# A change to a kernel

A Trainium2 kernel in raw Bass. Each change is traced through the code before it is run; then its result is given, and at the end why.

## The inputs

The reference program's inputs, by name, type and shape:

~~~text
x: float32 [32, 64, 256]
ctx_768: float32 [32, 1601, 192]
mask_BxS2_bk0: bool [32, 1601]
mask_BxS2_bf1: bool [32, 1601]
L0_xattn_ln_x_g: float32 [192]
L0_xattn_ln_x_b: float32 [192]
L0_xattn_ln_l_g: float32 [256]
L0_xattn_ln_l_b: float32 [256]
L0_xattn_qn_g: float32 [64]
L0_xattn_kn_g: float32 [64]
L0_xattn_Wq: float32 [256, 256]
L0_xattn_Wkv: float32 [512, 192]
L0_xattn_Wlkv: float32 [512, 256]
L0_xattn_Wo: float32 [256, 256]
L0_xattn_bo: float32 [256]
L0_attn_Wq: float32 [256, 256]
L0_attn_bq: float32 [256]
L0_attn_Wk: float32 [256, 256]
L0_attn_bk: float32 [256]
L0_attn_Wv: float32 [256, 256]
L0_attn_bv: float32 [256]
L0_attn_Wg: float32 [256, 256]
L0_attn_bg: float32 [256]
L0_attn_Wo: float32 [256, 256]
L0_attn_bo: float32 [256]
L0_ffn_w1: float32 [1024, 256]
L0_ffn_conv_w: float32 [1024, 1, 3]
L0_ffn_conv_b: float32 [1024]
L0_ffn_w2: float32 [256, 1024]
L1_xattn_Wq: float32 [256, 256]
L1_xattn_Wk: float32 [192, 256]
L1_xattn_Wv: float32 [192, 256]
L1_xattn_Wo: float32 [256, 256]
L1_attn_Wqk: float32 [256, 128]
L1_attn_bqk: float32 [128]
L1_attn_gamma: float32 [2, 128]
L1_attn_beta: float32 [2, 128]
L1_attn_Wv: float32 [256, 256]
L1_attn_bv: float32 [256]
L1_attn_rel_emb: float32 [32, 1]
L1_ffn_wg: float32 [256, 8]
L1_ffn_W1: float32 [8, 256, 1024]
L1_ffn_b1: float32 [8, 1024]
L1_ffn_W2: float32 [8, 1024, 256]
L1_ffn_b2: float32 [8, 256]
~~~

## The kernel

This version passes the check below. Parts that the changes do not touch are left out, as marked.

~~~python
import numpy as np
import concourse.bass as bass
from concourse import mybir
from contextlib import ExitStack
from itertools import zip_longest
F32 = mybir.dt.float32
F32R = mybir.dt.float32r
BF16 = mybir.dt.bfloat16
U8 = mybir.dt.uint8
U32 = mybir.dt.uint32
I32 = mybir.dt.int32
ALU = mybir.AluOpType
# ... lines 13 to 20 left out
def nth(batch, per_batch, k):
    return batch * per_batch + (k + 1)
class Chain:
    def __init__(self, engine, sem):
        self.engine, self.sem, self.before, self.base, self.k = engine, sem, 0, 0, 0
# ... lines 26 to 36 left out
def wait_apart(engine):
    engine.nop(nofuse=True)
# ... lines 39 to 43 left out
class Memory:
# ... lines 45 to 47 left out
    def sbuf(self, name, shape, dtype=F32):
        return self.ctx.enter_context(self.nc.sbuf_tensor(f"{self.stage}_{name}", shape, dtype))
    def psum(self, name, shape, dtype=F32):
        return self.ctx.enter_context(self.nc.psum_tensor(f"{self.stage}_{name}", shape, dtype))
    def sem(self, name):
        if name not in self.sems:
            self.sems[name] = self.nc.alloc_semaphore(f"{self.stage}_{name}")
        return self.sems[name]
# ... lines 56 to 62 left out
class Stream:
    def __init__(self, m, number):
        self.m, self.number = m, number
    def sbuf(self, name, shape, dtype=F32):
        return self.m.sbuf(f"{name}{self.number}", shape, dtype)
    def psum(self, name, shape, dtype=F32):
        return self.m.psum(f"{name}{self.number}", shape, dtype)
    def sem(self, name):
        return self.m.sem(f"{name}{self.number}")
# ... lines 72 to 110 left out
def by_token(nc, out, xT, w, halves=2):
# ... lines 112 to 115 left out
def by_dim(nc, out, xT, w, halves=2):
# ... lines 117 to 124 left out
def latent_projections(nc, consts, x, ln_g, ln_b, qn_g, kn_g, WqT, WlkvT, qT, klT, vl):
    N, D = x.shape
    GT = GROUP * TOK
    with ExitStack() as ctx:
        m = Memory(nc, ctx, "lp")
        sem = m.sem
# ... lines 131 to 191 left out
        def _(act):
            load_exp_and_ln(nc)
            act.wait_ge(sem("const_in"), 112)
            def work(b, r):
# ... lines 196 to 212 left out
                nc.scalar.activation(b.rn[:], b.rn[:], ACT.Exp, scale=-0.5).then_inc(b.sem("rn"), 1)
                yield
                act.wait_ge(b.sem("qT_ps"), r + 1)
                nc.scalar.activation(b.qkT[:, 0], b.pT[:], ACT.Copy).then_inc(b.sem("qT"), 1)
# ... lines 217 to 282 left out
KEYS = 124
CHUNKS = [(0, 4), (4, 3), (7, 3), (10, 3)]
NKT = 13
def latent_cross_attention(nc, consts, ctx_x, ctxT, mask, g, b, WkvT, qT, klT, vl, oT):
    NB, S2, DC = ctx_x.shape
    H = DC // 2
    PAD = NKT * KEYS
    LAST = S2 - (NKT - 1) * KEYS
    L = qT.shape[1] // NB
# ... lines 292 to 294 left out
    with ExitStack() as ctx:
        m = Memory(nc, ctx, "xa")
        sem = m.sem
# ... lines 298 to 338 left out
        augk = m.sbuf("augk", [96, 2, PAD + L], BF16)
        augq = m.sbuf("augq", [96, 256], BF16)
        maxes = m.sbuf("maxes", [128, 2, 2, 5])
        most = m.sbuf("most", [128, 2])
        neghi = m.sbuf("neghi", [128, 2], BF16)
        negmax = m.sbuf("negmax", [128, 2, 65])
        junk = m.sbuf("junk", [128, 2, 4 * KEYS], BF16)
        P = m.sbuf("P", [128, 2, 512])
# ... lines 347 to 351 left out
        ring = [m.psum(f"ring{k}", [128, 512]) for k in range(4)]
        sc = [m.psum(f"sc{k}", [128, 512]) for k in range(2)]
# ... lines 354 to 368 left out
        for kind, c in ROUNDS:
# ... lines 370 to 385 left out
        PLACE = {f[0]: n for n, f in enumerate(FILLS) if f}
# ... lines 387 to 416 left out
        def upto(engine, name, value):
            if not (isinstance(value, int) and value <= 0):
                engine.wait_ge(sem(name), value)
# ... lines 420 to 424 left out
        def _(sp):
# ... lines 426 to 476 left out
            def step(kind, c, n, s):
# ... lines 478 to 481 left out
                if kind == "PV" and c in (1, 3, 4, 6):
                    if there(n + 3):
                        sp.wait_ge(sem("pv"), nth(n, 7, c))
# ... lines 485 to 497 left out
        def _(pool):
# ... lines 499 to 501 left out
            nc.gpsimd.memset(bwide[:], 0.0).then_inc(sem("set"), 1)
# ... lines 503 to 508 left out
            nc.gpsimd.memset(negmax[:], 0.0).then_inc(sem("set"), 1)
            pool.wait_ge(sem("set"), 2)
            nc.gpsimd.memset(augk[0:1, :, :], 1.0)
            nc.gpsimd.memset(negmax[:, :, 64:65], 1.0).then_inc(sem("set"), 1)
            pool.wait_ge(sem("set"), 3)
            nc.gpsimd.memset(augk[32:33, :, :], 1.0).then_inc(sem("set"), 1)
            pool.wait_ge(sem("set"), 4)
            def step(kind, c, n, s):
                p, t = s % 2, s % DEEP
                if kind == "Q":
                    pool.wait_ge(sem("small_in"), 80 * (n + 1))
                    if not early(n, 2):
                        pool.wait_ge(sem("pv"), (n - 1) * 7)
# ... lines 522 to 527 left out
                    nc.gpsimd.tensor_scalar(augk[64:65, p, 0:PAD], mask8[64:65, t, :], -1.0, -MASKED, ALU.add, ALU.mult).then_inc(sem("augk"), 1)
                    pool.wait_ge(sem("augk"), nth(n, 1, 0))
# ... lines 530 to 546 left out
        def _(act):
            load_exp_and_ln(nc)
            act.wait_ge(sem("set"), 2)
            nc.scalar.activation(sig[:].rearrange("p t n -> p (t n)"), zero[:], ACT.Copy)
            nc.scalar.activation(wls[64:96, :], zero[64:96, 0:256], ACT.Copy).then_inc(sem("cleared"), 1)
# ... lines 552 to 554 left out
            nc.scalar.activation(bh[64:67, :], wk[64:67, 2, :], ACT.Copy).then_inc(sem("wh"), 1)
            act.wait_ge(sem("set"), 4)
            def step(kind, c, n, s):
# ... lines 558 to 560 left out
                if kind == "YA":
# ... lines 562 to 567 left out
                    nc.scalar.activation(raw[0:KEYS, t, t0:t0 + nt, DC], lnv[0:KEYS, t0:t0 + nt], ACT.Exp, scale=0.5).then_inc(sem("sigma"), 1)
                    act.wait_ge(sem("sigma"), nth(n, 4, c))
                    nc.scalar.activation(sig[0:KEYS, t0:t0 + nt, 64:67:2],
                                         raw[0:KEYS, t, t0:t0 + nt, DC].unsqueeze(2).to_broadcast([KEYS, nt, 2]), ACT.Copy).then_inc(sem("sighi"), 1)
                if kind == "SE":
# ... lines 573 to 576 left out
                    nc.scalar.activation(xhs[64:96, k0:k0 + W], ring[f % 4][64:96, 0:W], ACT.Copy).then_inc(sem("srow"), 1)
                if kind == "X":
# ... lines 579 to 581 left out
                    nc.scalar.activation(xh[:, k0:k0 + W], xTr[:, 0, k0:k0 + W], ACT.Copy).then_inc(sem("xhi"), 1)
# ... lines 583 to 596 left out
                if kind == "R":
# ... lines 598 to 601 left out
                    nc.scalar.activation(r, r, ACT.Exp, scale=-0.5).then_inc(sem("krn0"), 1)
                if kind == "KT":
                    for h in range(2):
                        f = PLACE["KT", c, h]
                        act.wait_ge(sem("kT_ps"), nth(n, 8, 2 * c + h))
                        if h == 0 and c == 0 and not early(n, 2):
                            act.wait_ge(sem("pv"), (n - 1) * 7)
                        nc.scalar.activation(kT[:, p, h, k0:k0 + W], ring[f % 4][:, 0:W], ACT.Copy).then_inc(sem("kT_out"), 1)
                if kind == "M":
# ... lines 611 to 613 left out
                    nc.scalar.activation(augq[0:65, :], ring[f % 4][0:65, 0:256], ACT.Copy).then_inc(sem("augq"), 1)
                if kind == "B":
                    act.wait_ge(sem("s_ps"), nth(n, 7, c))
# ... lines 617 to 625 left out
                    i.then_inc(sem("exped"), 1)
# ... lines 627 to 633 left out
                if kind == "F2":
# ... lines 635 to 638 left out
                    nc.scalar.activation(o_sb[:, p], ring[f % 4][:, 0:256].rearrange("p (o q) -> p o q", o=2), ACT.Copy).then_inc(sem("o_sb"), 1)
            schedule(step, act)
        @block.tensor
        def _(pe):
# ... lines 643 to 665 left out
            def step(kind, c, n, s):
# ... lines 667 to 669 left out
                if kind == "ST":
                    pe.wait_ge(sem("siglo"), nth(n, 4, c))
                    bank = room((kind, c, 0), n)
# ... lines 673 to 675 left out
                if kind == "K":
# ... lines 677 to 679 left out
                    for h2 in range(2):
                        bank = room((kind, c, h2), n)
                        for t in range(2 * h2, min(nt, 2 * h2 + 2)):
                            keys = slice(k0 + t * KEYS, k0 + (t + 1) * KEYS)
# ... lines 684 to 690 left out
                if kind == "KT":
                    pe.wait_ge(sem("khat"), nth(n, 4, c))
                    for o in range(2):
                        bank = room((kind, c, o), n)
# ... lines 695 to 698 left out
                if kind == "A":
                    pe.wait_ge(sem("kTr"), nth(n, 4, c))
                    pe.wait_ge(sem("q_r"), nth(n, 1, 0))
                    for o in range(2):
                        bank = room((kind, c, o), n)
                        nc.tensor.matmul(bank[:, 0:W], qblkr[:, p, o, :], kTr[:, c % 2, o, 0:W], start=True, stop=True).then_inc(sem("a_ps"), 1)
                if kind == "AL":
                    bank = room((kind, c, 0), n)
# ... lines 707 to 709 left out
                if kind == "M":
                    pe.wait_ge(sem("negmax"), nth(n, 1, 0))
                    bank = room((kind, c, 0), n)
# ... lines 713 to 715 left out
                if kind == "B":
                    s_ = sc[(c + p) % 2]
                    if c == 0:
                        pe.wait_ge(sem("augq"), nth(n, 1, 0))
                        pe.wait_ge(sem("augk"), nth(n, 1, 0))
# ... lines 721 to 730 left out
                    i.then_inc(sem("s_ps"), 1)
                if kind == "PV":
                    pe.wait_ge(sem("exped"), nth(n, 7, c))
# ... lines 734 to 745 left out
                    i.then_inc(sem("pv"), 1)
                if kind == "F1":
                    pe.wait_ge(sem("accn"), nth(n, 1, 0))
                    bank = room((kind, c, 0), n)
# ... lines 750 to 754 left out
                if kind == "F2":
                    pe.wait_ge(sem("accT"), nth(n, 1, 0))
                    bank = room((kind, c, 0), n)
# ... lines 758 to 765 left out
        def _(dve):
# ... lines 767 to 769 left out
            dve.wait_ge(sem("set"), 1)
# ... lines 771 to 777 left out
            v.tensor_copy(wf[H:H + 1, 1, :], sc[0][H:H + 1, :]).then_inc(sem("wf"), 1)
# ... lines 779 to 786 left out
            def step(kind, c, n, s):
# ... lines 788 to 801 left out
                if kind == "YB":
                    dve.wait_ge(sem("sighi"), nth(n, 4, c))
                    if not early(n, DEEP):
                        dve.wait_ge(sem("exped"), (n - 2) * 7)
                    v.tensor_scalar(nlr[0:KEYS, t3, t0:t0 + nt], lnv[0:KEYS, t0:t0 + nt], -0.5, None, ALU.mult)
                    v.tensor_tensor(sig[0:KEYS, t0:t0 + nt, 65], raw[0:KEYS, t3, t0:t0 + nt, DC], sig[0:KEYS, t0:t0 + nt, 64].bitcast(F32),
                                    ALU.subtract).then_inc(sem("siglo"), 1)
                if kind == "X":
# ... lines 810 to 813 left out
                    v.tensor_tensor(xhl[64:128, cols], xTr[0:64, 1, cols], xhl[0:64, cols].bitcast(F32), ALU.subtract).then_inc(sem("xlo"), 1)
# ... lines 815 to 828 left out
                if kind == "A":
                    if c == 0:
                        dve.wait_ge(sem("mbias"), nth(n, 1, 0))
                    for o in range(2):
# ... lines 833 to 836 left out
                        v.tensor_tensor_reduce(out=junk[:, o, 0:W], in0=ring[f % 4][:, 0:W], in1=mbias[:, p, k0:k0 + W],
                                               scale=1.0, scalar=-3.0e38, op0=ALU.add, op1=ALU.max,
                                               accum_out=maxes[:, p, o, c:c + 1]).then_inc(sem("maxed"), 1)
                if kind == "AL":
                    f = PLACE["AL", 0, 0]
                    dve.wait_ge(sem("a_ps"), nth(n, 9, 8))
                    v.tensor_reduce(maxes[:, p, :, 4], ring[f % 4][:, 0:128].rearrange("p (o k) -> p o k", o=2),
                                    AX.X, ALU.max).then_inc(sem("maxed"), 1)
                if kind == "mred":
                    dve.wait_ge(sem("maxed"), nth(n, 9, 8))
# ... lines 847 to 850 left out
                    v.scalar_tensor_tensor(out=negmax[:, :, 32], in0=most[:], scalar=-1.0, in1=neghi[:], op0=ALU.mult, op1=ALU.subtract).then_inc(sem("negmax"), 1)
                if kind == "F0":
                    dve.wait_ge(sem("pv"), nth(n, 7, 6))
# ... lines 854 to 877 left out
def gated_attention_and_ffn(nc, consts, x, oT, W, x2, q3T):
    N, D = x.shape
    GT = GROUP * TOK
    S = 64
# ... lines 882 to 885 left out
    with ExitStack() as ctx:
        m = Memory(nc, ctx, "gf")
        sem = m.sem
# ... lines 889 to 891 left out
        rows = m.sbuf("rows", [128, TOK])
# ... lines 893 to 1012 left out
        def _(pool):
            nc.gpsimd.memset(rows[:], 0.0).then_inc(sem("zero"), 1)
            nc.gpsimd.memset(mhalf[:], -0.5)
            nc.gpsimd.memset(ones[:], 1.0)
            nc.gpsimd.memset(padded[:], 0.0).then_inc(sem("set"), 1)
            pool.wait_ge(sem("zero"), 1)
            wait_apart(pool)
            nc.gpsimd.memset(rows[0:1], 1.0).then_inc(sem("row0"), 1)
            pool.wait_ge(sem("row0"), 1)
            wait_apart(pool)
            nc.gpsimd.memset(rows[32:33], 1.0).then_inc(sem("row0"), 1)
            pool.wait_ge(sem("row0"), 2)
            pool.wait_ge(sem("first_in"), FIRST)
            pool.wait_ge(sem("set"), 1)
# ... lines 1027 to 1041 left out
        def _(act):
            act.wait_ge(sem("first_in"), FIRST)
            nc.scalar.activation(identb[:], ident[:], ACT.Copy).then_inc(sem("identb"), 1)
            nc.scalar.activation(bhl[:], braw[:], ACT.Copy).then_inc(sem("bhi"), 1)
            act.wait_ge(sem("row0"), 2)
            nc.scalar.activation(rowsr[:], rows[:], ACT.Copy).then_inc(sem("rowsr"), 1)
            def attention(g):
                yield 7.5
                act.wait_ge(sem("lT_ps"), 2 * g + 1)
                nc.scalar.activation(lT[:], dim(pB), ACT.Copy).then_inc(sem("lT"), 1)
# ... lines 1052 to 1065 left out
                nc.scalar.activation(vb[:], tok(pA), ACT.Copy).then_inc(sem("vb"), 1)
# ... lines 1067 to 1071 left out
                nc.scalar.activation(lT[:], dim(pB), ACT.Copy, scale=0.5).then_inc(sem("lT"), 1)
            def ffn(g):
                if g == 0:
# ... lines 1075 to 1077 left out
                    nc.scalar.activation(h2r[:], w2[:], ACT.Abs, accum_out=wsum[:, 1:2]).then_inc(sem("wsum"), 1)
                yield 1
                act.wait_ge(sem("s_ps"), 2 * g + 1)
                if g:
                    act.wait_ge(sem("hs"), g * NF)
                nc.scalar.activation(srow[:], pH[:, 0:GT], ACT.Copy).then_inc(sem("srow"), 1)
                yield 1.8
                act.wait_ge(sem("xqT_ps"), g + 1)
                nc.scalar.activation(xqT[:], pE[:, 0:GT].bitcast(BF16).rearrange("p (k n) -> p k n", k=2), ACT.Copy).then_inc(sem("xqT"), 1)
# ... lines 1087 to 1100 left out
                act.wait_ge(sem("s_ps"), 2 * g + 2)
                nc.scalar.activation(srow2[:], pF[:, 0:GT], ACT.Copy).then_inc(sem("srow2"), 1)
                yield 35
                act.wait_ge(sem("l2_ps"), g + 1)
                nc.scalar.activation(lT2[:], dim(pG), ACT.Copy).then_inc(sem("lT2"), 1)
# ... lines 1106 to 1109 left out
                nc.scalar.activation(q3[:, g % 2], dim(pG), ACT.Copy, scale=0.25).then_inc(sem("q3"), 1)
            groups(attention, ffn)
        @block.tensor
        def _(pe):
# ... lines 1114 to 1162 left out
            def ffn(g):
                if g == 0:
                    yield -28
                    pe.wait_ge(sem("set"), 1)
# ... lines 1167 to 1173 left out
                i.then_inc(sem("s_ps"), 1)
# ... lines 1175 to 1202 left out
                i.then_inc(sem("s_ps"), 1)
# ... lines 1204 to 1221 left out
        def _(dve):
# ... lines 1223 to 1225 left out
            dve.wait_ge(sem("set"), 1)
            dve.wait_ge(sem("bhi"), 1)
            chain.step(v.tensor_tensor(blo[32:64], braw[32:64], bhl[32:64].bitcast(F32), ALU.subtract))
# ... lines 1229 to 1238 left out
            def normed(b, tag, X, Y, r):
                dve.wait_ge(sem(tag + "_rstd"), r)
                newton_rsqrt(chain, v, b.rstd[:], b.var[:], b.tmp[:])
                for t in range(GROUP):
                    i = v.tensor_scalar(Y[:, t, :], X[:, t, :], b.moments[:, t, 0:1], b.rstd[:, t:t + 1], ALU.subtract, ALU.mult)
                i.then_inc(sem(tag + "_norm"), 1)
            def attention(g):
# ... lines 1246 to 1287 left out
                if g >= 2:
                    dve.wait_ge(sem("s_ps"), 2 * (g - 1))
# ... lines 1290 to 1296 left out
                v.tensor_scalar(xq[:, g % 2], ln[:], ROUND, None, ALU.subtract).then_inc(sem("xq"), 1)
            def ffn(g):
                X = x1[:, g % 2]
                if g == 0:
# ... lines 1301 to 1306 left out
                    for k, (w, wq) in enumerate(((w1, w1q), (w2, w2q))):
                        yield -20 + 8 * k
                        chain.step(v.tensor_scalar(scr, w[:].rearrange("p a b -> p (a b)"), wscale[:, k:k + 1], ROUND, ALU.mult, ALU.add))
                        chain.step(v.tensor_scalar(scr, scr, ROUND, 1.0, ALU.subtract, ALU.min))
# ... lines 1311 to 1343 left out
                for f in range(0, NF, 2):
# ... lines 1345 to 1352 left out
                    v.tensor_scalar(h2q[:, f:f + 2], h2r[:, f:f + 2], ROUND, ROUND, ALU.add, ALU.subtract).then_inc(sem("h2q"), 1)
# ... lines 1354 to 1365 left out
def wide_cross_attention(nc, consts, ctxT, mask, Wkv, qT, oT):
    NB, DC, S2 = ctxT.shape
    H = DC // 2
    W2 = S2 + S2 % 2
    LAST = S2 - (NKT - 1) * KEYS
    L = qT.shape[1] // NB
# ... lines 1372 to 1377 stand in the diff
        sem = m.sem
        ident = m.sbuf("ident", [128, 128])
        raw = m.sbuf("raw", [128, 2, W2])
# ... lines 1381 to 1384 left out
        khi = m.sbuf("khi", [128, 2, 2, W2], F32R)
        klo = m.sbuf("klo", [128, 2, 2, W2], F32R)
        val = m.sbuf("val", [128, 2, NKT, NH, VW])
        qf = m.sbuf("qf", [128, 2, 4 * L])
        qhi = m.sbuf("qhi", [128, 2, 2, 4 * L], F32R)
        qlo = m.sbuf("qlo", [128, 2, 2, 4 * L], F32R)
        mask8 = m.sbuf("mask8", [128, W2], U8)
        some = m.sbuf("some", [128, 2])
        count = m.sbuf("count", [128, 1])
# ... lines 1394 to 1404 stand in the diff
        accs = m.sbuf("accs", [128, 256])
# ... lines 1406 to 1412 stand in the diff
                  ("A", 5), ("B", 4), ("A", 6), ("B", 5), ("A", 7), ("X", 3), ("V1", 0), ("V0", 1), ("PV", 3), ("PV", 4),
                  ("A", 8), ("B", 6), ("A", 9), ("B", 7), ("A", 10), ("Sn", 0), ("K", 3), ("V1", 1), ("Qn", 0), ("PV", 5), ("PV", 6),
                  ("A", 11), ("B", 8), ("A", 12), ("B", 9), ("Xn", 0), ("Sn", 1), ("V0", 2), ("V1", 2), ("PV", 7), ("PV", 8),
                  ("A", 13), ("B", 10), ("A", 14), ("B", 11), ("A", 15), ("Sn", 2), ("V0", 3), ("V1", 3), ("mred", 0), ("PV", 9), ("PV", 10),
                  ("B", 12), ("Q1n", 0), ("Xn", 1), ("Kn", 0), ("M", 0), ("PV", 11), ("PV", 12), ("F0", 0)]
        OF_B = ("B", "PV", "F0")
# ... lines 1419 to 1421 left out
        for kind, c in ROUNDS[turn:] + ROUNDS[:turn]:
# ... lines 1423 to 1428 left out
            elif kind == "A":
                FILLS += [((kind, c, o), "maxed", 32, 2 * c + o, 0) for o in range(2)]
            elif kind == "M":
                FILLS += [((kind, c, 0), "augq", 1, 0, -1)]
            elif kind == "F1":
                FILLS += [((kind, c, 0), "lden", 1, 0, -2)]
        while len(FILLS) % len(ring):
            FILLS.append(None)
        PLACE = {f[0]: n for n, f in enumerate(FILLS) if f}
# ... lines 1438 to 1471 left out
        def pbuf(c, p):
            return PBUF[NKT * p + c]
        def back(c, p):
            t = NKT * p + c
            return next(d for d in range(1, 2 * NKT) if PBUF[t - d] == PBUF[t])
        def first(n, *more):
            return isinstance(n, int) and n == 0 and all(more)
# ... lines 1479 to 1487 stand in the diff
            sp.dma_start(ident[:], consts["ident"]).then_inc(sem("const_in"), 16)
            sp.dma_start(sel[:], consts["sel"]).then_inc(sem("const_in"), 16)
            for rows, k, dims in ((slice(0, 128), 0, slice(0, 128)), (slice(0, 64), 1, slice(128, 192)),
                                  (slice(64, 128), 1, slice(0, 64)), (slice(0, 128), 2, slice(64, 192))):
                sp.dma_start(w_raw[rows, k, :], Wkv[dims, :]).then_inc(sem("const_in"), 16)
            sp.wait_ge(sem("zeroed"), 1)
            def load_ctx(c, n):
                k0, w = columns(c)
                w = min(w, S2 - k0)
                for k, (d0, d1) in enumerate(((0, 128), (128, DC))):
# ... lines 1498 to 1509 left out
            def step(kind, c, n, p):
# ... lines 1511 to 1515 left out
                if kind == "L":
                    sp.wait_ge(sem("xlo"), nth(n - 1, 4, c))
                    wait_apart(sp)
# ... lines 1519 to 1525 stand in the diff
                    sp.wait_ge(sem("o_sb"), nth(n, 1, 0))
                    dst = oT[:, bass.ds(n * L, L)].rearrange("(g j d) i -> j d g i", j=4, d=16)
                    for j in range(4):
# ... lines 1529 to 1534 left out
        def _(pool):
            nc.gpsimd.memset(raw[:], 0.0)
            nc.gpsimd.memset(mask8[:], 0)
            nc.gpsimd.memset(qf[:], 0.0).then_inc(sem("zeroed"), 1)
# ... lines 1539 to 1552 stand in the diff
                    wait_apart(pool)
                    nc.gpsimd.tensor_scalar(some[:, 0:1], count[:], 1.0, None, ALU.min)
                    nc.gpsimd.tensor_scalar(some[:, 1:2], count[:], 1.0, -MASKED, ALU.min, ALU.mult).then_inc(sem("some"), 1)
                    pool.wait_ge(sem("some"), nth(n, 1, 0))
                    if not (isinstance(n, int) and n < 2):
                        pool.wait_ge(sem("maxed"), (n - 1) * 32)
                    wait_apart(pool)
# ... lines 1560 to 1570 stand in the diff
        def _(act):
# ... lines 1572 to 1578 stand in the diff
                    act.wait_ge(sem(f"raw_in{c}"), (n + 1) * 32)
                    if not first(n):
                        act.wait_ge(sem("v_ps"), nth(n - 1, 8, 2 * c + 1))
                    nc.scalar.activation(xst[:, 0, k0:k0 + w], raw[:, 0, k0:k0 + w], ACT.Copy)
                    nc.scalar.activation(xst[0:64, 1, k0:k0 + w], raw[0:64, 1, k0:k0 + w], ACT.Copy).then_inc(sem("xhi"), 1)
                if kind == "K":
                    k0, w = columns(c)
                    for o in range(2):
# ... lines 1587 to 1593 stand in the diff
                    if not first(n):
                        act.wait_ge(sem("some"), n)
                    nc.scalar.activation(mcopy[:], mask8[:], ACT.Copy, accum_out=count[:]).then_inc(sem("counted"), 1)
# ... lines 1597 to 1610 stand in the diff
                    f = PLACE["V", c, h]
                    act.wait_ge(sem("v_ps"), nth(n, 8, 2 * c + h))
                    if h == 0 and c == 0 and not (isinstance(n, int) and n < 2):
                        act.wait_ge(sem("pv"), (n - 1) * NKT)
                    t = t0 + 2 * h
                    nk = min(2, nt - 2 * h)
# ... lines 1617 to 1627 stand in the diff
                        act.wait_ge(sem("o_sb"), n)
                    nc.scalar.activation(accs[:], acc[:], ACT.Copy).then_inc(sem("accs"), 1)
                if kind == "F1":
                    f = PLACE["F1", 0, 0]
                    act.wait_ge(sem("den_ps"), nth(n, 1, 0))
                    nc.scalar.activation(den[:], ring[f % 3][:, 0:256], ACT.Ln).then_inc(sem("lden"), 1)
                    act.wait_ge(sem("lden"), nth(n, 1, 0))
                    nc.scalar.activation(den[:], den[:], ACT.Exp, scale=-1.0).then_inc(sem("rden"), 1)
            schedule(step, act)
        @block.tensor
        def _(pe):
            pe.wait_ge(sem("const_in"), 96)
            pe.wait_ge(sem("wlo"), 1)
            def room(key, n):
# ... lines 1642 to 1652 left out
                upto(pe, name, nth(b + off, per, j))
                return ring[f % 3]
            def project(out, x, w, by_key):
                for k, (a, part) in enumerate(((0, whi), (0, wlo), (1, whi), (1, wlo), (2, whi))):
# ... lines 1657 to 1659 left out
            def step(kind, c, n, p):
                if kind == "K":
                    k0, w = columns(c)
                    pe.wait_ge(sem("xlo"), nth(n, 4, c))
                    for o in range(2):
                        bank = room((kind, c, o), n)
                        i = project(bank[:, 0:w], slice(k0, k0 + w), slice(128 * o, 128 * o + 128), False)
                        i.then_inc(sem("k_ps"), 1)
                if kind in ("V0", "V1"):
# ... lines 1669 to 1671 left out
                    bank = room(("V", c, h), n)
                    for k in range(min(2, nt - 2 * h)):
                        t = t0 + 2 * h + k
                        w = KEYS if t < NKT - 1 else LAST
                        i = project(bank[0:w, 256 * k:256 * k + 256], slice(t * KEYS, t * KEYS + w), slice(256, 512), True)
                    i.then_inc(sem("v_ps"), 1)
                if kind == "A":
                    k0, w = columns(c // 4)
                    o, s = c % 4 // 2, c % 2
# ... lines 1681 to 1715 stand in the diff
                    if c == 0:
                        pe.wait_ge(sem("val"), nth(n, 8, 7))
                        if first(n):
# ... lines 1719 to 1721 left out
                    for h in range(NH):
                        j, g = h % 4, h // 4
                        i = nc.tensor.matmul(acc[32 * j:32 * j + VW, 64 * g:64 * g + 64], val[0:w, p, c, h, :],
                                             P[0:w, pbuf(c, p), place(h):place(h) + 64], start=c == 0 and g == 0, stop=c == NKT - 1, skip_group_check=True)
                    i.then_inc(sem("pv"), 1)
                if kind == "F1":
                    pe.wait_ge(sem("accs"), nth(n, 1, 0))
                    if isinstance(n, int) and n >= NB - 2:
                        for name, per in (("maxed", 32), ("val", 8), ("klo", 8), ("augq", 1)):
                            pe.wait_ge(sem(name), per * NB)
                        pe.wait_ge(sem("lden"), n)
                        bank = ring[PLACE["F1", 0, 0] % 3]
                    else:
                        bank = room((kind, c, 0), n)
                    nc.tensor.matmul(bank[:, 0:256], sel[:], accs[:], start=True, stop=True).then_inc(sem("den_ps"), 1)
            schedule(step, pe)
        @block.vector
        def _(dve):
            v = nc.vector
            chain = Chain(dve, sem("dve"))
# ... lines 1742 to 1748 stand in the diff
                    dve.wait_ge(sem("xhi"), nth(n, 4, c))
                    cols = slice(k0, k0 + w)
                    hi = [xst[:, k, cols].bitcast(F32) for k in range(2)]
                    v.tensor_tensor(xst[64:128, 1, cols], raw[0:64, 0, cols], hi[0][0:64], ALU.subtract)
                    v.tensor_tensor(xst[0:64, 2, cols], raw[64:128, 0, cols], hi[0][64:128], ALU.subtract)
                    v.tensor_tensor(xst[64:128, 2, cols], raw[0:64, 1, cols], hi[1][0:64], ALU.subtract).then_inc(sem("xlo"), 1)
                if kind == "K":
                    k0, w = columns(c)
                    for o in range(2):
                        f = PLACE["K", c, o]
                        dve.wait_ge(sem("khi"), nth(n, 8, 2 * c + o))
                        v.tensor_tensor(klo[:, p, o, k0:k0 + w], ring[f % 3][:, 0:w],
                                        khi[:, p, o, k0:k0 + w].bitcast(F32), ALU.subtract).then_inc(sem("klo"), 1)
                if kind == "Q2":
                    dve.wait_ge(sem("qhi"), nth(n, 1, 0))
# ... lines 1764 to 1769 stand in the diff
                        f = PLACE["A", c, k]
                        dve.wait_ge(sem("a_ps"), nth(n, 32, 2 * c + k))
                        if not first(n, c == 0):
                            dve.wait_ge(sem("maxed"), nth(n, 32, 2 * c + k - 2))
# ... lines 1774 to 1789 stand in the diff
                        dve.wait_ge(sem(f"o_out{p}"), 32 * n - 32 * p)
                    v.tensor_tensor(o_sb[:, p, :], accs[:], den[:], ALU.mult).then_inc(sem("o_sb"), 1)
            schedule(step, dve, chain, 2 * STEADY)
# ... lines 1793 to 1798 left out
def laplacian_attention_and_router(nc, consts, x2, oT, W, x4, xn, logits, buf):
    N, D = x2.shape
    GT = GROUP * TOK
    S = 64
    R = N // (2 * GT)
    E = W["wg"].shape[1]
    with ExitStack() as ctx:
        m = Memory(nc, ctx, "la")
        sem = m.sem
        ident = m.sbuf("ident", [128, 128])
        half = m.sbuf("half", [128, 128])
# ... lines 1810 to 1822 left out
        for b in streams:
# ... lines 1824 to 1841 left out
            b.pA, b.pB, b.pC, b.pD = (b.psum(f"p{k}", [128, 512]) for k in "ABCD")
# ... lines 1843 to 1848 left out
        def halves(w):
            return w.rearrange("(k p) n -> p k n", p=128)
        loads = [(ident[:], consts["ident"]), (half[:], consts["half"]), (buckets[:], consts["buckets"]), (rel[:], W["rel"].partition_broadcast(128)),
                 (wo[:], halves(W["Wo3"])), (wqk[:], halves(W["Wqk"])), (wv[:], halves(W["Wv4"])), (wg[:], halves(W["wg"])),
# ... lines 1853 to 1896 left out
        def _(act):
            act.wait_ge(sem("const_in"), NL)
            def work(b, r):
# ... lines 1900 to 1904 left out
                nc.scalar.activation(b.lT[:], dim(b.pB), ACT.Copy).then_inc(b.sem("lT"), 1)
# ... lines 1906 to 1917 left out
                nc.scalar.activation(b.lT[:], dim(b.pB), ACT.Copy).then_inc(b.sem("lT"), 1)
# ... lines 1919 to 1921 left out
                nc.scalar.activation(b.lg[:], b.pD[:, 0:GROUP * E].rearrange("p (t e) -> p t e", e=E), ACT.Copy).then_inc(b.sem("lg"), 1)
# ... lines 1923 to 1963 left out
        def _(dve):
# ... lines 1965 to 1975 left out
            def work(b, r):
# ... lines 1977 to 2008 left out
                v.scalar_tensor_tensor(out=b.attn[:], in0=b.num[:], scalar=1.0, in1=half[:].unsqueeze(1).to_broadcast([128, GROUP, 128]), op0=ALU.add, op1=ALU.mult).then_inc(b.sem("attn"), 1)
# ... lines 2010 to 2022 left out
def routed_experts(nc, consts, x4, xn, logits, W, buf, ybuf, out):
    N, D = x4.shape
# ... lines 2025 to 2031 left out
    NW = 6
    assert TE * ROWS == CAP
    with ExitStack() as ctx:
        m = Memory(nc, ctx, "ex")
        sem = m.sem
        ident = m.sbuf("ident", [128, 128])
        upto = m.sbuf("upto", [128, 128])
# ... lines 2039 to 2065 left out
        pX = m.psum("pX", [128, 2, 512])
        pH = m.psum("pH", [128, 4, 512])
        pY = m.psum("pY", [128, 2, 512])
# ... lines 2069 to 2071 left out
        def weights_in(sp, e):
            at, s = e % NW, sem(f"w_in{e % NW}")
            sp.dma_start(w1[:, at], W["W1"][e].rearrange("(k p) n -> p k n", p=128)).then_inc(s, 16)
            sp.dma_start(w2[:, at], W["W2"][e].rearrange("(k p) n -> p k n", p=128)).then_inc(s, 16)
            sp.dma_start(b2[:, at], W["b2"][e].partition_broadcast(128)).then_inc(s, 16)
# ... lines 2077 to 2080 left out
        def _(sp):
            sp.dma_start(lg[:], logits.rearrange("(t p) e -> p t e", p=TOK)).then_inc(sem("lg_in"), 16)
            for dst, src in ((ident[:], consts["ident"]), (upto[:], consts["upto"]), (order[:], consts["order"]), (b1[:], W["b1"])):
# ... lines 2084 to 2109 left out
        def _(act):
            act.wait_ge(sem("shifted"), 1)
            nc.scalar.activation(ex[:], ex[:], ACT.Exp).then_inc(sem("exp"), 1)
            act.wait_ge(sem("const_in"), 64)
            def expert(e, par):
                act.wait_ge(sem("xT_ps"), e + 1)
                nc.scalar.activation(xeT[:, par], pX[:, :, 0:CAP], ACT.Copy).then_inc(sem("xT"), 1)
# ... lines 2117 to 2124 left out
        def _(pe):
            pe.wait_ge(sem("const_in"), 64)
            pe.wait_ge(sem("oh"), 1)
            pe.wait_ge(sem("set"), 1)
            flat = oh[:].rearrange("p t e -> p (t e)")
            nc.tensor.matmul(pH[:, 0, 0:NT * E], ones[:], flat, start=True, stop=True)
            nc.tensor.matmul(pH[:, 1, 0:NT * E], upto[:], flat, start=True, stop=True).then_inc(sem("rank_ps"), 1)
            pe.wait_ge(sem("ranked"), 1)
            def expert(e):
                i, par, at = e // 2, e % 2, e % NW
# ... lines 2135 to 2156 left out
        def _(pool):
            nc.gpsimd.memset(ones[:], 1.0).then_inc(sem("set"), 1)
# ... lines 2159 to 2170 left out
        def _(dve):
# ... lines 2172 to 2177 left out
            v.tensor_tensor(ex[:], lg[:], wide(mx[:]), ALU.subtract).then_inc(sem("shifted"), 1)
# ... lines 2179 to 2210 left out
            def expert(e):
                i, par, at = e // 2, e % 2, e % NW
# ... lines 2213 to 2217 left out
                v.tensor_tensor(ye[:, par, 2], pY[0:ROWS, 1, 0:D], b2[0:ROWS, at], ALU.add).then_inc(sem("ye"), 1)
# ... lines 2219 to 2227 left out
def relative_buckets(seq_len, buckets=32, max_distance=128):
    at = np.arange(seq_len)
# ... lines 2230 to 2248 left out
def perceiver(nc, a, out):
    N, D = a["x"].shape
# ... lines 2251 to 2253 left out
        return nc.dram_tensor(name, shape, F32, kind="Internal").ap()
# ... lines 2255 to 2264 left out
def layout(i):
    x, ctx = i["x"], i["ctx_768"]
    B, S, D = x.shape
    F = i["L0_ffn_w1"].shape[0]
    E = i["L1_ffn_b1"].shape[0]
    def halves(v):
# ... lines 2271 to 2291 left out
def kernel(**inputs):
# ... lines 2293 to 2295 left out
    B, S, D = given["x"].shape
# ... lines 2297 to 2303 left out
~~~

## The check

Each version is built for the chip and then run in the instruction-level simulator with its race detector on. The run must end, and the outputs must be finite and agree with the reference within bounds. A version can fail by a data race, a semaphore race, a deadlock, NaN or inf, wrong values, a read of memory that it has not written, or a refusal by the build. The simulator fills memory that was never written with NaN and refuses most reads of bytes that still belong to an earlier tile.

## Change 1, to the kernel above

~~~diff
--- before.py
+++ after.py
@@ -1372,6 +1372,7 @@
     NP = 8
     NH = 16
     VW = 17
+    NPAIR = (NKT + 1) // 2
     STEADY = 14
     with ExitStack() as ctx:
         m = Memory(nc, ctx, "xb")
@@ -1394,11 +1395,11 @@
         mcopy = m.sbuf("mcopy", [128, W2], BF16)
         mbias = m.sbuf("mbias", [128, 2, W2], BF16)
         augk = m.sbuf("augk", [128, 2, W2], BF16)
-        augq = m.sbuf("augq", [128, 2, 512], BF16)
+        augq = m.sbuf("augq", [128, 2, 256], BF16)
         maxes = m.sbuf("maxes", [128, 2, NP, 4])
         most = m.sbuf("most", [128, NP])
         neghi = m.sbuf("neghi", [128, NP], BF16)
-        negmax = m.sbuf("negmax", [128, 4, 128])
+        negmax = m.sbuf("negmax", [128, 2, 128])
         junk = m.sbuf("junk", [128, 2, 4 * KEYS], BF16)
         P = m.sbuf("P", [128, 4, 1024])
         sel = m.sbuf("sel", [128, 128])
@@ -1406,7 +1407,7 @@
         den = m.sbuf("den", [128, 256])
         o_sb = m.sbuf("o_sb", [128, 2, 256])
         ring = [m.psum(f"ring{k}", [128, 512]) for k in range(3)]
-        sc = [m.psum(f"sc{k}", [128, 1024]) for k in range(2)]
+        sc = m.psum("sc", [128, 4, 512])
         acc = m.psum("acc", [128, 256])
         ROUNDS = [("Ln", 0), ("Ln", 1), ("A", 0), ("B", 0), ("A", 1), ("B", 1), ("A", 2), ("X", 2), ("K", 1), ("F1", 0), ("PV", 0),
                   ("A", 3), ("B", 2), ("A", 4), ("B", 3), ("S", 3), ("K", 2), ("V0", 0), ("F2", 0), ("Q2", 0), ("PV", 1), ("PV", 2),
@@ -1479,9 +1480,13 @@
         def upto(engine, name, value):
             if not (isinstance(value, int) and value <= 0):
                 engine.wait_ge(sem(name), value)
+        def strip(k, s):
+            return 2 * k + s
+        def rows(r):
+            return slice(32 * r, 32 * r + 32)
         def place(h):
             g, j = h // 4, h % 4
-            return 512 * (g % 2) + 256 * (g // 2) + 64 * j
+            return 256 * strip(g % 2, j // 2) + 128 * (g // 2) + 64 * (j % 2)
         block = ctx.enter_context(nc.Block())
         @block.sync
         def _(sp):
@@ -1519,7 +1524,8 @@
                     load_ctx(c, n)
                 if kind == "Q2" and not last:
                     sp.wait_ge(sem("qlo"), nth(n, 1, 0))
-                    sp.wait_ge(sem("augk"), nth(n, 2, 1))
+                    wait_apart(sp)
+                    sp.wait_ge(sem("augk"), nth(n, 4, 3))
                     wait_apart(sp)
                     load_small(n + 1)
                 if kind == "F2":
@@ -1539,14 +1545,12 @@
             nc.gpsimd.memset(augk[:], 0.0)
             nc.gpsimd.memset(negmax[:], 0.0).then_inc(sem("set"), 1)
             pool.wait_ge(sem("set"), 1)
-            nc.gpsimd.memset(augk[0:2, :, :], 1.0).then_inc(sem("set"), 1)
-            pool.wait_ge(sem("set"), 2)
-            nc.gpsimd.memset(augk[64:66, :, :], 1.0).then_inc(sem("set"), 1)
-            pool.wait_ge(sem("set"), 3)
-            for k in range(2):
-                nc.gpsimd.memset(negmax[:, :, 64 * k + 32:64 * k + 33], 1.0)
+            for r in range(4):
+                nc.gpsimd.memset(augk[32 * r:32 * r + 3, :, :], 1.0).then_inc(sem("set"), 1)
+                pool.wait_ge(sem("set"), 2 + r)
+                nc.gpsimd.memset(negmax[:, :, 32 * r:32 * r + 1], 1.0)
             nc.gpsimd.memset(val[:], 1.0).then_inc(sem("set"), 1)
-            pool.wait_ge(sem("set"), 4)
+            pool.wait_ge(sem("set"), 6)
             def step(kind, c, n, p):
                 if kind == "Q":
                     pool.wait_ge(sem("counted"), nth(n, 1, 0))
@@ -1560,11 +1564,12 @@
                     nc.gpsimd.tensor_scalar(mbias[:, p, :], mask8[:], -1.0, some[:, 1:2], ALU.add, ALU.mult).then_inc(sem("mbias"), 1)
                     pool.wait_ge(sem("mbias"), nth(n, 1, 0))
                     if not (isinstance(n, int) and n < 2):
-                        pool.wait_ge(sem("s_ps"), (n - 1) * NKT)
+                        pool.wait_ge(sem("s_ps"), (n - 1) * NPAIR)
                     wait_apart(pool)
-                    for k, r in enumerate((32, 96)):
+                    for k in range(4):
+                        r = 32 * k
                         nc.gpsimd.tensor_scalar(augk[r:r + 1, p, :], mask8[r:r + 1, :], -1.0, some[r:r + 1, 1:2], ALU.add, ALU.mult).then_inc(sem("augk"), 1)
-                        pool.wait_ge(sem("augk"), nth(n, 2, k))
+                        pool.wait_ge(sem("augk"), nth(n, 4, k))
                         wait_apart(pool)
             schedule(step, pool)
         @block.scalar
@@ -1572,7 +1577,7 @@
             load_exp_and_ln(nc)
             act.wait_ge(sem("const_in"), 96)
             nc.scalar.activation(whi[:], w_raw[:], ACT.Copy).then_inc(sem("whi"), 1)
-            act.wait_ge(sem("set"), 4)
+            act.wait_ge(sem("set"), 6)
             def step(kind, c, n, p):
                 if kind == "S":
                     k0, w = columns(c)
@@ -1587,7 +1592,7 @@
                         f = PLACE["K", c, o]
                         act.wait_ge(sem("k_ps"), nth(n, 8, 2 * c + o))
                         if o == 0 and c == 0 and not (isinstance(n, int) and n < 2):
-                            act.wait_ge(sem("s_ps"), (n - 1) * NKT)
+                            act.wait_ge(sem("s_ps"), (n - 1) * NPAIR)
                         nc.scalar.activation(khi[:, p, o, k0:k0 + w], ring[f % 3][:, 0:w], ACT.Copy).then_inc(sem("khi"), 1)
                 if kind == "Q":
                     act.wait_ge(sem("small_in"), (n + 1) * 9 * 16)
@@ -1597,14 +1602,14 @@
                 if kind == "Q1":
                     act.wait_ge(sem("some"), nth(n, 1, 0))
                     if not (isinstance(n, int) and n < 2):
-                        act.wait_ge(sem("s_ps"), (n - 1) * NKT)
+                        act.wait_ge(sem("s_ps"), (n - 1) * NPAIR)
                     nc.scalar.activation(qhi[:, p], qf[:], ACT.Copy, scale=some[:, 0:1]).then_inc(sem("qhi"), 1)
                 if kind == "M":
                     f = PLACE["M", 0, 0]
                     act.wait_ge(sem("m_ps"), nth(n, 1, 0))
                     if not (isinstance(n, int) and n < 2):
-                        act.wait_ge(sem("s_ps"), (n - 1) * NKT)
-                    nc.scalar.activation(augq[:, p, :], ring[f % 3][:], ACT.Copy).then_inc(sem("augq"), 1)
+                        act.wait_ge(sem("s_ps"), (n - 1) * NPAIR)
+                    nc.scalar.activation(augq[:, p, :], ring[f % 3][:, 0:256], ACT.Copy).then_inc(sem("augq"), 1)
                 if kind in ("V0", "V1"):
                     t0, nt = CHUNKS[c]
                     h = int(kind == "V1")
@@ -1617,11 +1622,13 @@
                     w = KEYS if t < NKT - 1 else LAST
                     nc.scalar.activation(val[0:w, p, t:t + nk, :, 0:16].rearrange("p t h d -> p (t h) d"),
                                          ring[f % 3][0:w, 0:256 * nk].rearrange("p (a d) -> p a d", d=16), ACT.Copy).then_inc(sem("val"), 1)
-                if kind == "B":
-                    w = KEYS if c < NKT - 1 else LAST
-                    act.wait_ge(sem("s_ps"), nth(n, NKT, c))
-                    upto(act, "pv", nth(n, NKT, c - back(c, p)))
-                    nc.scalar.activation(P[0:w, pbuf(c, p), :], sc[(c + p) % 2][0:w, :], ACT.Exp).then_inc(sem("exped"), 1)
+                if kind == "B" and (c % 2 or c == NKT - 1):
+                    act.wait_ge(sem("s_ps"), nth(n, NPAIR, c // 2))
+                    for t in range(c - c % 2, c + 1):
+                        w = KEYS if t < NKT - 1 else LAST
+                        upto(act, "pv", nth(n, NKT, t - back(t, p)))
+                        half = slice(256 * (t % 2), 256 * (t % 2) + 256)
+                        nc.scalar.activation(P[0:w, pbuf(t, p), :].rearrange("p (r n) -> p r n", r=4), sc[0:w, :, half], ACT.Exp).then_inc(sem("exped"), 1)
                 if kind == "F0":
                     act.wait_ge(sem("pv"), nth(n, NKT, NKT - 1))
                     if not first(n):
@@ -1681,35 +1688,37 @@
                     pe.wait_ge(sem("khi"), nth(n, 8, 2 * (c // 4) + o))
                     pe.wait_ge(sem("qhi"), nth(n, 1, 0))
                     for k in range(2):
-                        half = slice(64 * k, 64 * k + 64)
+                        r = rows(strip(k, s))
                         bank = room((kind, c, k), n)
-                        i = nc.tensor.matmul(bank[:, 0:w], qhi[half, p, o, 128 * s:128 * s + 128], khi[half, p, o, k0:k0 + w], start=True, stop=True)
+                        i = nc.tensor.matmul(bank[:, 0:w], qhi[r, p, o, 128 * s:128 * s + 128], khi[r, p, o, k0:k0 + w], start=True, stop=True)
                         i.then_inc(sem("a_ps"), 1)
                 if kind == "M":
                     pe.wait_ge(sem("negmax"), nth(n, 1, 0))
                     bank = room((kind, c, 0), n)
-                    for a in range(4):
+                    for a in range(2):
                         i = nc.tensor.transpose(bank[:, 128 * a:128 * a + 128], negmax[:, a, :], ident[:])
                     i.then_inc(sem("m_ps"), 1)
                 if kind == "B":
-                    s = sc[(c + p) % 2]
                     w = KEYS if c < NKT - 1 else LAST
                     keys = slice(c * KEYS, c * KEYS + w)
+                    at = 256 * (c % 2)
                     if c == 0:
                         pe.wait_ge(sem("augq"), nth(n, 1, 0))
-                        pe.wait_ge(sem("augk"), nth(n, 2, 1))
+                        pe.wait_ge(sem("augk"), nth(n, 4, 3))
                         pe.wait_ge(sem("qlo"), nth(n, 1, 0))
                         pe.wait_ge(sem("klo"), nth(n, 8, 7))
-                    upto(pe, "exped", nth(n, NKT, c - 2))
-                    halves = [slice(64 * k, 64 * k + 64) for k in range(2)]
-                    for k, half in enumerate(halves):
-                        nc.tensor.matmul(s[0:w, 512 * k:512 * k + 512], augk[half, p, keys], augq[half, p, :], start=True, stop=True)
+                    if c % 2 == 0:
+                        upto(pe, "exped", nth(n, NKT, c - 1))
+                    for r in range(4):
+                        nc.tensor.matmul(sc[0:w, r, at:at + 256], augk[rows(r), p, keys], augq[rows(r), p, :], start=True, stop=True)
                     for kk, q in ((khi, qhi), (khi, qlo), (klo, qhi)):
                         for o in range(2):
-                            for k, half in enumerate(halves):
-                                i = nc.tensor.matmul(s[0:w, 512 * k + 256 * o:512 * k + 256 * o + 256], kk[half, p, o, keys], q[half, p, o, :],
+                            for r in range(4):
+                                i = nc.tensor.matmul(sc[0:w, r, at + 128 * o:at + 128 * o + 128], kk[rows(r), p, o, keys],
+                                                     q[rows(r), p, o, 128 * (r % 2):128 * (r % 2) + 128],
                                                      start=False, stop=True, skip_group_check=True)
-                    i.then_inc(sem("s_ps"), 1)
+                    if c % 2 or c == NKT - 1:
+                        i.then_inc(sem("s_ps"), 1)
                 if kind == "PV":
                     w = KEYS if c < NKT - 1 else LAST
                     pe.wait_ge(sem("exped"), nth(n, NKT, c))
@@ -1742,7 +1751,7 @@
             v.memset(acc[:], 0.0).then_inc(sem("acc0"), 1)
             dve.wait_ge(sem("whi"), 1)
             v.tensor_tensor(wlo[:], w_raw[:], whi[:].bitcast(F32), ALU.subtract).then_inc(sem("wlo"), 1)
-            dve.wait_ge(sem("set"), 4)
+            dve.wait_ge(sem("set"), 6)
             def step(kind, c, n, p):
                 if kind == "X":
                     k0, w = columns(c)
@@ -1764,6 +1773,7 @@
                     v.scalar_tensor_tensor(out=qlo[:, p], in0=qf[:], scalar=some[:, 0:1], in1=qhi[:, p].bitcast(F32), op0=ALU.mult, op1=ALU.subtract).then_inc(sem("qlo"), 1)
                 if kind == "A":
                     k0, w = columns(c // 4)
+                    o, s = c % 4 // 2, c % 2
                     if c == 0:
                         dve.wait_ge(sem("mbias"), nth(n, 1, 0))
                     for k in range(2):
@@ -1774,16 +1784,16 @@
                         wait_apart(chain.engine)
                         v.tensor_tensor_reduce(out=junk[:, k, 0:w], in0=ring[f % 3][:, 0:w], in1=mbias[:, p, k0:k0 + w],
                                                scale=1.0, scalar=-3.0e38, op0=ALU.add, op1=ALU.max,
-                                               accum_out=maxes[:, p, 2 * (c % 4) + k, c // 4:c // 4 + 1]).then_inc(sem("maxed"), 1)
+                                               accum_out=maxes[:, p, 4 * o + strip(k, s), c // 4:c // 4 + 1]).then_inc(sem("maxed"), 1)
                 if kind == "mred":
                     dve.wait_ge(sem("maxed"), nth(n, 32, 31))
                     if not first(n):
                         dve.wait_ge(sem("m_ps"), n)
-                    parts = negmax[:].rearrange("p a (k x) -> p (a k) x", x=64)
+                    parts = negmax[:].rearrange("p o (r x) -> p (o r) x", x=32)
                     chain.step(v.tensor_reduce(most[:], maxes[:, p], AX.X, ALU.max))
                     chain.step(v.tensor_scalar(neghi[:], most[:], -1.0, None, ALU.mult))
-                    v.tensor_copy(parts[:, :, 0], neghi[:])
-                    v.scalar_tensor_tensor(out=parts[:, :, 1], in0=most[:], scalar=-1.0, in1=neghi[:], op0=ALU.mult, op1=ALU.subtract).then_inc(sem("negmax"), 1)
+                    v.tensor_copy(parts[:, :, 1], neghi[:])
+                    v.scalar_tensor_tensor(out=parts[:, :, 2], in0=most[:], scalar=-1.0, in1=neghi[:], op0=ALU.mult, op1=ALU.subtract).then_inc(sem("negmax"), 1)
                 if kind == "F2":
                     dve.wait_ge(sem("rden"), nth(n, 1, 0))
                     if not (isinstance(n, int) and n < 2):
~~~

### Trace

1. Hunks in order.
- `NPAIR` = (13+1)//2 = 7.
- `augq` becomes [128,2,256], `negmax` [128,2,128].
- `sc` becomes one PSUM tensor [128,4,512].
- New `strip`, `rows`, and a new `place`.
- SP: the `augk` wait becomes nth(n,4,3).
- Pool set-up: four strips of `augk` and `negmax`; "set" reaches 6.
- Pool Q: `s_ps` counted by NPAIR; four `augk` rows.
- ACT: "set" 6, `s_ps` waits, `augq` copy of 256 columns, B exps in pairs.
- PE A: 32-row strips. M: two transposes. B: row tiles into `sc[:, r]`, `s_ps` per pair.
- DVE: "set" 6, `maxes` index, `parts` columns 1 and 2.

2. Name `rows`. The SP function has `for rows, k, dims in ...`, a local of that function, so the PE's `rows(r)` is untouched. ACT's `half` is local to its `step`.

3. PSUM space. Ring 3 banks + `sc` 4 + `acc` 1 = 8 banks, 16 KiB, the same total as before. SBUF shrinks.

4. Semaphore "set". The `negmax` memset gives 1, r=0..3 give 2..5, each awaited by `wait_ge(set, 2 + r)`, and `val` gives 6. The last `negmax` column memset (r=3) has no increment of its own and is followed by the `val` memset. The passing form had that shape. ACT and DVE wait for 6, signalled by a later instruction on the same Pool queue. The Trainium skill, "GPSIMD Engine Reference", describes per-core FIFO order with completion across all eight cores, so each core finishes its share of the column memset before its share of `val`. Start partitions are 0, 32, 64, 96. Pool's later write to `augk[r:r+1]` follows its wait for 6.

5. Counts. `augk`: 4 increments per batch; SP and PE wait for 4n+4, and Pool for 4n+k+1. `s_ps`: increments at c=1,3,5,7,9,11,12, which is 7. ACT waits for 7n+c//2+1: c=1→1, c=11→6, c=12→7. `(n-1)*NPAIR` means all of batch n−2, the last user of parity p. `exped` remains 13 per batch. Each count matches its producer.

6. `sc` reuse. At even c PE waits for `exped` ≥ 13n+c. At c=2 that is tiles 0 and 1; at c=12 tiles 0..11; at c=0 the whole previous batch. At odd c no wait is needed, because ACT starts reading only after that c's increment. ACT's reads and PE's writes of the four banks never overlap. Four row tiles write four different banks. Tile c=12 writes [0:LAST], columns 0:256, and ACT reads exactly that. The c=1 `start=True` clears the bank's bits only, after tile 0's accumulation has been issued, and its 256 columns are set again before the `start=False` matmuls. `s_ps` rides on the last matmul; the Trainium skill, "TensorE: Matmul & The Clock Gate", states that matmuls end in program order.

7. Does the paired exp create a wait cycle? PE order in a round: B0, B1, PV0, B2, B3, PV1, PV2, B4, B5, PV3, PV4, B6, B7, PV5, PV6, B8, B9, PV7, PV8, B10, B11, PV9, PV10, B12, PV11, PV12.
- PV0 needs exp0 (after B1). PV2 needs exp2 (after B3). PV4 follows B5, PV6 B7, PV8 B9, PV10 B11, PV12 B12.
- B2 needs exp0 and exp1, which need PVs of the previous batch. B4 needs exp3, which needs the PV of tile 3−back; PE has issued PV0..2 by then, enough for any back ≥ 1.
- At PV0 the only exp needed is exp0. At PV1/PV2: exp2 needs PV(2−back), and PV1 precedes PV2 on PE. exp1 came earlier.
- B2 needs exp1, which needs PV(1−back), with PV0 not yet issued, so back ≥ 2 for tile 1. The old B3 needed exp1 after PV0; the old B2 needed exp0. `PBUF` is left out; back=1 would mean tiles 0 and 1 share a buffer among four.
- B12 needs exp11, which needs PV(11−back) ≤ PV10, already issued.
- On ACT the even exp moves later. Between B0 and B1 lies only A1, and likewise A4, A7, A9, A12, A14; A has no ACT work. The PE wait is stricter: B2 needs exp1, issued on ACT before X2/K1, and K1's copy needs only PE work issued before B2. No cycle appears in the printed lines.

8. Values in A. The old matmul contracted 64 rows (half k) against q columns 128s. The new one uses `strip(k,s)` = 2k+s, 32 rows, with the same columns. This is equivalent if `qf` is block-diagonal: 16-row head j' (0..3 in a half) fills columns 64j'. Then columns 128s hold heads 2s and 2s+1, in rows 32s..32s+32 of half k, which is strip 2k+s. The load lines are left out. `memset(qf, 0.0)`, 4·L columns, 8 loads besides the mask (9·16), and the old `64 * j` in `place` fit this form.

9. `maxes` → `augq`. Index 4o+strip covers 0..7, once for each c//4. `parts` is (o r), index 4o+r, with x=32, so columns 32r+1 and 32r+2 take hi and lo, and column 32r holds 1. After the transposes, `augq` rows 32r..32r+2 are (1, hi, lo), with columns 128o+i. `augk` rows are (mask bias, 1, 1), and rows 3..31 are zero on both sides. The product is mask − max. `mask8` rows 0 and 64 are newly read. `mbias` already reads `mask8[:]` and `some[:, 1:2]` on all partitions, so they hold the mask.

10. B and `place`. `sc[w, r, at+128o ..]` = k strip r, chunk o, against q columns 128(r%2), matching A with s = r%2. `P` column = 256r + 128o + 64·(head in strip). The old layout had k = g%2, o = g//2, j. The new one gives r = strip(g%2, j//2), 128·(g//2), 64·(j%2), which is consistent. h=15 gives 768+128+64 = 960, ending at 1024.

11. Operand legality. float32r matmuls now start at partitions 32 and 96 with K=32. lhsT and rhs share their start partition. The Trainium skill, "TensorE: Matmul & The Clock Gate", gives tile positions at 0/32/64/96 and measures four row tiles. The ACT read spans four banks with shape [w,4,256] on both sides, 1024 elements. In A the ring banks see different row tiles on successive fills, separated by `room` waits on the reader. M writes and ACT reads 0:256.

12. Weighing. Counts, bank exclusion and index maps close. The riskiest new access is the single `sc`, shared by PE and ACT. It is closed by `upto(pe, "exped", nth(n, NKT, c - 1))` and the paired `s_ps` wait. The remaining doubts are the unprinted `PBUF` and q layout, and the row tile at 96. The forecast is that the version passes.

Verdict before the run: it passes the check (chance of passing: 77 in 100).

### Result

The version failed with a data race.

~~~text
RaceCondition: Serialization hazard (Pool instruction with Q7 core 2 writing SBUF partitions 32-47 then Pool instruction with Q7 core 0 writing SBUF partitions 32-47): the earlier instruction is Pool instruction #568 and engine Pool is only synchronized with Pool instructions through #567 when the current instruction issues; two Q7 cores both reading, or both writing, the same 16 SBUF partitions at the same time can corrupt data and hang the Pool engine (seen on trn2 hardware). Make the Pool engine wait for the earlier instruction's completion before it issues the current one.
Earlier instruction:
I-24578 :  PL Memset wait:S[xb_set]>=2 out=[dt.float32@xb_negmax_set:[[256, 128], [128, 2]]] mode=Const constant=1065353216 
Current instruction:
I-24579 :  PL Memset out=[dt.bfloat16@xb_augk_set+102528:[[3204, 3], [1, 3204]]] mode=Const constant=16256  update:S[xb_set]++1
~~~

## Trying a fix

The earlier instruction, #568, is `negmax[:, :, 0:1]` at r=0, on all 128 partitions, so Q7 core 2 writes partitions 32-47. The current one is the r=1 memset of `augk[32:35]`: offset 102528 = 32·3204. Its cores count from start partition 32, so core 0 writes 32-47. The `wait_ge(set, 2)` fused to #568 covers only #567, `augk[0:3]`; the `negmax` memset has no increment. The change set this off by putting an unawaited full-partition memset before each shifted one in `for r in range(4)`; r=2 and r=3 repeat it. Shifted memsets need every earlier overlapping write awaited. Moving the `negmax` memsets behind the loop supplies that: all of them and `val` start at partition 0, and counts stay at 6. The `augk` rows in Pool's Q are already awaited one by one.

~~~diff
--- before.py
+++ after.py
@@ -1549,4 +1549,5 @@
                 nc.gpsimd.memset(augk[32 * r:32 * r + 3, :, :], 1.0).then_inc(sem("set"), 1)
                 pool.wait_ge(sem("set"), 2 + r)
+            for r in range(4):
                 nc.gpsimd.memset(negmax[:, :, 32 * r:32 * r + 1], 1.0)
             nc.gpsimd.memset(val[:], 1.0).then_inc(sem("set"), 1)
~~~

Each `augk` memset now issues only after the previous one completed, and the first `negmax` memset waits for "set" 5. The four column memsets and `val` share start partition 0, hence the same core split, and need no waits between them. "set" still reaches 6 and the instruction count is unchanged. The remaining risk is a second fault that this early one hid, in the row tiles, the paired exp or the unprinted `qf` layout. Chance of passing: 80 in 100.

The patched version passed the check.

The run confirms that moving the `negmax` column memsets behind the `augk` memsets removes the reported race, with the "set" counts intact; the patched version was not run on a chip. The patch cures the fault, adds no wait and keeps the change. It gives up only the interleaving of the two kinds of memset. One correction: the wait on #568 does not cover "only #567"; the message says "through #567". No other printed place needs mending.

## Why change 1 failed

Two Q7 cores must not both write, or both read, the same 16 partitions at once, even in different tensors. The rule comes from the message, which reports corruption and hangs on trn2; the chip was not run. The Trainium skill, "GPSIMD Engine Reference", agrees that consecutive Pool instructions are no barrier between cores.

Before the change, a wait stood before and after `augk[64:66, :, :]`, and the `negmax` column memsets came after both waits.

The trace in hindsight. Step 4 went wrong. It examined only one neighbour pair: "The last `negmax` column memset (r=3) has no increment of its own and is followed by the `val` memset." That pair is two 128-partition writes. The step noted "Start partitions are 0, 32, 64, 96" and moved on, assuming that per-core FIFO order covers every pair, and passing over the cited page's warning on consecutive Pool instructions.

Unrolling two trips of the loop would have shown the pair with no wait. The removed lines showed the discipline: waits on "set" for 2 and 3 around `augk[64:66, :, :]`, with all column memsets after them. "The passing form had that shape" holds only for r=3. Step 12 therefore named the wrong riskiest access.

The semaphore counts of step 5 and the index maps of steps 9 and 10 recount correctly. Step 7 has two slips that do not bear on this failure: A6, not A7, stands between B4 and B5, and PV0 stands before B2 in the order that the step itself lists, so "with PV0 not yet issued" is false and "back ≥ 2 for tile 1" does not follow from it.

To carry over. When Pool memsets are merged into one loop, unroll two trips and check each pair of instructions with no completion wait between them, across the trip boundary too. The cores are counted from the start partition, so a Pool compute instruction that starts at partition 32 (and, by inference, 64 or 96) must wait for the completion of an earlier one in which a different core writes the 16 partitions that it writes, or reads those that it reads, even when the tensors differ. Two that start at the same partition split the cores alike and need no wait for this hazard.
